# A change to a kernel

A Trainium2 kernel in Tile. Each change is traced through the code before it is run; then its result is given, and at the end why.

## The inputs

From the reference program:

~~~python
kernel_name = 'mk_prb_d2_jaxref_r8_587b2d'
~~~

The reference program's inputs, by name, type and shape:

~~~text
L0_attn_query: float32 [4, 1024, 128]
L0_attn_key: float32 [4, 256, 128]
L0_attn_value: float32 [4, 256, 128]
L0_attn_in_proj_weight: float32 [384, 128]
L0_attn_out_proj_weight: float32 [128, 128]
L0_ffn_w_gate: float32 [352, 128]
L0_ffn_w_up: float32 [352, 128]
L0_ffn_w_down: float32 [128, 352]
L1_attn_Wq: float32 [128, 128]
L1_attn_Wk: float32 [128, 128]
L1_attn_Wv: float32 [128, 128]
L1_attn_Wo: float32 [128, 128]
L1_attn_bo: float32 [128]
L1_attn_Wconv: float32 [128, 128, 3]
L1_ffn_gate_w: float32 [128, 8]
L1_ffn_bias: float32 [8]
L1_ffn_up_w: float32 [8, 128, 512]
L1_ffn_up_b: float32 [8, 512]
L1_ffn_down_w: float32 [8, 512, 128]
L1_ffn_down_b: float32 [8, 128]
L1_ffn_sw_up: float32 [128, 512]
L1_ffn_sb_up: float32 [512]
L1_ffn_sw_down: float32 [512, 128]
L1_ffn_sb_down: float32 [128]
~~~

## The kernel

This version passes the check below. Parts that the changes do not touch are left out, as marked.

~~~python
from contextlib import ExitStack
import concourse.bass as bass
import concourse.tile as tile
from concourse import mybir
from concourse._compat import with_exitstack
from concourse.masks import make_identity
F32 = mybir.dt.float32
I32 = mybir.dt.int32
BF = mybir.dt.bfloat16
AF = mybir.ActivationFunctionType
ALU = mybir.AluOpType
AX = mybir.AxisListType
PSUM = bass.MemoryType.PSUM
P = 128
NEG = -1e30
EPS = 1e-5
class Stream:
    def __init__(self, gen, total):
        self.gen, self.total, self.done, self.live = gen, total, 0.0, True
    def step(self):
        try:
            self.done += next(self.gen) or 0.0
        except StopIteration:
            self.live = False
def weave(*streams):
    streams = [s for s in streams if s is not None]
    while True:
        live = [s for s in streams if s.live]
        if not live:
            return
        min(live, key=lambda s: s.done / s.total).step()
@with_exitstack
def block_kernel(ctx: ExitStack, tc: tile.TileContext, a: dict, out: bass.AP):
    nc = tc.nc
    x_in = a["L0_attn_query"]
    B, T, E = x_in.shape
    H = 16
    D = E // H
    G = 4
    NT = T // P
# ... lines 41 to 58 stand in the diff
    count = [0]
    def mk(pool, shape, dtype, tag):
        count[0] += 1
        return pool.tile(shape, dtype, tag=tag, name=f"{tag}_{count[0]}")
    def const(shape, dtype, tag):
        return mk(cp, shape, dtype, tag)
    def big():
        return mk(p_big, [P, 2, 512], F32, "big")
    def misc():
        return mk(p_misc, [P, 512], F32, "misc")
    ident = const([P, P], F32, "ident")
    make_identity(nc, ident)
    identb = const([P, P], BF, "identb")
    nc.vector.tensor_copy(identb, ident)
    def mask(tag, width, base, step, cm):
        m = const([P, width], BF, tag)
        nc.gpsimd.memset(m, 0.0)
        nc.gpsimd.affine_select(
            out=m, in_=m, pattern=[[step, width]], compare_op=ALU.is_ge,
            fill=NEG, base=base, channel_multiplier=cm,
        )
        return m
    m0_q = mask("m0_q", P, 0, -1, 1)
    m1_q = [mask(f"m1_q{r}", 48, r, -3, 1) for r in range(3)]
    eps_c = const([P, NT, 1], F32, "eps_c")
# ... lines 84 to 91 stand in the diff
    VW = D + 1
    vaugs = []
    for layer, nkt in ((0, NT), (1, -(-TK1 // P))):
        pair = []
        for i in range(2):
            v = const([P, nkt, H * VW + 32], F32, f"vaug{layer}{i}")
            nc.vector.memset(v, 0.0)
            nc.vector.memset(
                v[:, :, : H * VW].rearrange("p j (h r) -> p j h r", r=VW)[:, :, :, D : D + 1], 1.0
            )
            pair.append(v)
        vaugs.append(pair)
    NSQ, NSK = 4, 3
    sqs, sks = [], []
    for i in range(NSQ):
        t_ = const([P, G, 512], BF, f"sq{i}")
        nc.vector.memset(t_, 0.0)
        sqs.append(t_)
    for i in range(NSK):
        t_ = const([P, G, T], BF, f"sk{i}")
        nc.vector.memset(t_, 0.0)
        nc.vector.memset(t_[96:99], 1.0)
        sks.append(t_)
    def load_x(b):
        x = const([P, NT, E], F32, f"x{b}")
        nc.sync.dma_start(out=x, in_=x_in[b].rearrange("(t p) e -> p t e", p=P))
        return x
    xs = [load_x(b) for b in range(B)]
    nat_in = mk(ring, [P, 3, E], F32, "ring")
    nc.sync.dma_start(out=nat_in, in_=a["L0_attn_in_proj_weight"].rearrange("(s p) e -> p s e", p=P))
    nat_wg = mk(ring, [P, 3, E], F32, "ring")
    nat_wu = mk(ring, [P, 3, E], F32, "ring")
    for nat, src in ((nat_wg, a["L0_ffn_w_gate"]), (nat_wu, a["L0_ffn_w_up"])):
        nc.sync.dma_start(out=nat[:, 0:2, :], in_=src[0:256, :].rearrange("(s p) e -> p s e", p=P))
# ... lines 126 to 153 stand in the diff
        return ps[:cols, :rows]
    def plain_w(tag, src):
        w = const([P, E], F32, tag)
        nc.vector.tensor_copy(w, transposed(src, P, P))
        return w
    def quant(dst, src, npart, nb):
        sc = mk(w2, [P, nb], F32, "qsc")[:npart]
        rs = mk(w2, [P, nb], F32, "qrs")[:npart]
        m = mk(w1, [P, nb, 16], F32, "qm")[:npart]
        mi = m.bitcast(I32)
        nc.vector.tensor_reduce(sc, src, axis=AX.X, op=ALU.max, apply_absolute_value=True)
        nc.vector.tensor_scalar(sc, sc, 1.0 / 6.0, 1e-12, ALU.mult, ALU.max)
        nc.vector.reciprocal(rs, sc)
        nc.vector.tensor_scalar(rs, rs, 1.0 - 2.0**-22, None, ALU.mult)
        nc.vector.tensor_tensor(dst, src, rs.unsqueeze(2).to_broadcast([npart, nb, 16]), ALU.mult)
        nc.vector.tensor_scalar(
            mi, dst.bitcast(I32), 0x7F800000, 0x00400000, ALU.bitwise_and, ALU.bitwise_or
        )
        nc.vector.tensor_scalar(m, m, 1.5, None, ALU.max)
        nc.vector.scalar_tensor_tensor(dst, dst, 2.0**-22, m, ALU.mult, ALU.add)
        nc.vector.tensor_tensor(dst, dst, m, ALU.subtract)
        nc.vector.scalar_tensor_tensor(
            dst, dst, 2.0**22, sc.unsqueeze(2).to_broadcast([npart, nb, 16]), ALU.mult, ALU.mult
        )
    def blocks(ap):
        return ap.rearrange("p (n k) -> p n k", k=16)
# ... lines 180 to 182 left out
    wgu = [const([P, INTER], F32, "wg"), const([P, INTER], F32, "wu")]
    for w, nat in zip(wgu, (nat_wg, nat_wu)):
        r = INTER - 256
        full = blocks(nat[:, 0:2, :].rearrange("p s e -> p (s e)"))
        quant(full, full, P, 16)
        quant(blocks(nat[:r, 2, :]), blocks(nat[:r, 2, :]), r, 8)
        for s, (i0, n) in enumerate(ICH):
            nc.scalar.copy(w[:, i0 : i0 + n], transposed(nat[:n, s, :], n, P))
    wd = const([P, len(ICH), E], F32, "wd")
    quant(blocks(nat_wd), blocks(nat_wd), P, INTER // 16)
    for s, (i0, n) in enumerate(ICH):
        nc.scalar.copy(wd[:n, s, :], transposed(nat_wd[:, i0 : i0 + n], P, n))
    def load_nat(name):
        nat = mk(ring, [P, E], F32, "ring")
# ... lines 197 to 201 left out
    wv1 = plain_w("wv1", load_nat("L1_attn_Wv"))
    wo1 = plain_w("wo1", load_nat("L1_attn_Wo"))
    nat_conv = mk(ring, [P, E, 3], F32, "ring")
    nc.sync.dma_start(out=nat_conv, in_=a["L1_attn_Wconv"])
# ... lines 206 to 222 stand in the diff
            nc.vector.bn_aggr(mv[:, t, :], st[:, t, :])
        nc.gpsimd.tensor_tensor(rstd, mv[:, :, 1:2], eps_c, ALU.add)
        nc.gpsimd.tensor_tensor(rstd, rstd, mhalf, ALU.pow)
        for t in range(NT):
            nc.vector.tensor_scalar(
                xn[:, t, :], x[:, t, :], mv[:, t, 0:1], rstd[:, t, :], ALU.subtract, ALU.mult
            )
        return xn
    def transpose_tokens(dst, src):
        for q in range(NT // 4):
            ps = misc()
            for t in range(4):
# ... lines 235 to 248 stand in the diff
            self.tk = TK1 if layer else T
            self.vis = Causal1() if layer else Causal0()
            self.vaug = vaugs[layer][b % 2]
            self.sk = {}
            self.ons = None
        def project(self, wq, wk, wv, srcq, srck):
# ... lines 255 to 279 stand in the diff
                for s_, (j, kp) in enumerate(kts):
                    nc.tensor.matmul(
                        ps[:kp, s_ * P : (s_ + 1) * P], srck[:, j * P : j * P + kp], wv,
                        start=True, stop=True,
                    )
                for kp in (P, kts[-1][1]) if kts[-1][1] < P else (P,):
                    some = [(s_, j) for s_, (j, n) in enumerate(kts) if n == kp]
                    s0, j1, n = some[0][0], some[0][1], len(some)
                    nc.vector.tensor_copy(
                        self.vaug[:kp, j1 : j1 + n, : H * VW].rearrange(
                            "p j (h r) -> p j h r", r=VW
                        )[:, :, :, 0:D],
                        ps[:kp, s0 * P : (s0 + n) * P].rearrange("p (j h d) -> p j h d", h=H, d=D),
                    )
                yield 1
    class Causal0:
        def by_query(self, i):
            return (i + 1) * P, i * P, m0_q
        def by_key(self, c):
            for j in range(4 * c + 4):
                q0 = max(c * 512, j * P)
                yield j, P, q0, P if j >= 4 * c else 0, 0, -1
    class Causal1:
# ... lines 303 to 315 left out
    class Unit:
        def __init__(self, ph, g, c):
            self.ph, self.g, self.c = ph, g, c
        def load(self):
            ph, g, c = self.ph, self.g, self.c
# ... lines 321 to 344 left out
        def maxima(self):
            sq, sk, c = self.sq, self.sk, self.c
            neg = mk(w2, [P, G, 4], F32, "neg")
            for t in range(4):
                kc, k0, m = self.ph.vis.by_query(4 * c + t)
                nh = 4 if kc <= 256 else 2 if kc <= 512 else 1
                for h0 in range(0, G, nh):
# ... lines 352 to 358 left out
                    for hh in range(nh):
                        h = h0 + hh
                        lhs = sq[:96, h, t * P : (t + 1) * P]
                        for n0 in range(0, kc, 512):
                            n1 = min(n0 + 512, kc)
# ... lines 364 to 370 left out
                    nc.vector.tensor_reduce(
                        neg[:, h0 : h0 + nh, t : t + 1], pv_[:, :, :kc],
                        axis=AX.X, op=ALU.max, negate=True,
# ... lines 374 to 377 left out
            flat = neg.rearrange("p h t -> p (h t)")
# ... lines 379 to 391 left out
        def weighted(self):
            ph, g, c, sq, sk = self.ph, self.g, self.c, self.sq, self.sk
            pv = mk(p_pv, [P, 512], F32, "pv")
            keys = list(ph.vis.by_key(c))
            def front(key):
                j, kp, q0, w, base, cm = key
# ... lines 398 to 400 left out
                for h0 in range(0, G, nh):
# ... lines 402 to 405 left out
                    for hh in range(nh):
                        nc.tensor.matmul(
                            ps[:kp, hh, :n], sk[:, h0 + hh, j * P : j * P + kp],
                            sq[:, h0 + hh, q0 - c * 512 : 512], start=True, stop=True,
                        )
                    nc.scalar.activation(pr[:kp, :, :n], ps[:kp, :, :n], AF.Exp, scale=SCALE)
                    if w:
                        nc.gpsimd.affine_select(
                            out=pr[:kp, :, :w], in_=pr[:kp, :, :w], pattern=[[0, nh], [1, w]],
                            compare_op=ALU.is_ge, fill=0.0, base=base, channel_multiplier=cm,
                        )
                    out_ += [pr[:, hh, :] for hh in range(nh)]
                    yield nh * n
                queue.append((key, out_))
            def back(key, prs):
                j, kp, q0, w, base, cm = key
                n = (c + 1) * 512 - q0
                for h in range(G):
                    h9 = (g * G + h) * VW
                    nc.tensor.matmul(
                        pv[32 * h : 32 * h + 32, q0 - c * 512 : 512],
                        ph.vaug[:kp, j, h9 : h9 + 32], prs[h][:kp, :n],
# ... lines 428 to 430 left out
            for key in keys:
                yield from front(key)
                if len(queue) > 1:
                    back(*queue.pop(0))
            while queue:
                back(*queue.pop(0))
# ... lines 437 to 443 stand in the diff
                    ps[:, t * P : (t + 1) * P], osb[:, t * P : (t + 1) * P], ident
                )
            v = ps.rearrange("p (t h r) -> p t h r", r=32, h=G)
            rs = mk(w2, [P, 4, G, 1], F32, "rsum")
            nc.vector.reciprocal(rs, v[:, :, :, D : D + 1])
            nc.vector.tensor_tensor(
                ph.ons[:, 4 * c : 4 * c + 4, 4 * g : 4 * g + 4, :],
                v[:, :, :, 0:D], rs.to_broadcast([P, 4, G, D]), ALU.mult,
            )
            yield 0
            if g == G - 1:
                self.finish()
        def finish(self):
            ph, c = self.ph, self.c
            wo = wo1 if ph.layer else wo0
            x = xs[ph.b]
            ps = misc()
            for t in range(4):
                nc.tensor.transpose(
                    ps[:, t * P : (t + 1) * P],
                    ph.ons[:, 4 * c + t, :, :].rearrange("p h d -> p (h d)"), ident,
                )
            oT = mk(w2, [P, 512], F32, "osb")
            nc.scalar.copy(oT, ps)
            ps = misc()
            for t in range(4):
                nc.tensor.matmul(
                    ps[:, t * P : (t + 1) * P], oT[:, t * P : (t + 1) * P], wo, start=True, stop=True
                )
# ... lines 473 to 479 stand in the diff
        yield from transpose_tokens(xnT, xn)
# ... lines 481 to 506 stand in the diff
            yield 1
            for t in (tp, tp + 1):
                ps = misc()
                hq = mk(w2, [P, len(ICH), P], F32, "hq")
                for s, (i0, n) in enumerate(ICH):
                    nc.tensor.transpose(ps[:n, s * P : (s + 1) * P], hh[:, t % 2, i0 : i0 + n], ident)
                full = INTER // P
                nc.scalar.copy(hq[:, :full, :], ps[:, : full * P].rearrange("p (s q) -> p s q", q=P))
                n = ICH[-1][1]
                nc.scalar.copy(hq[:n, full, :], ps[:n, full * P : (full + 1) * P])
                ps = misc()
                for s, (i0, n) in enumerate(ICH):
                    nc.tensor.matmul(
                        ps[:, :E], hq[:n, s, :], wd[:n, s, :], start=s == 0, stop=s == len(ICH) - 1
# ... lines 521 to 536 stand in the diff
        x3 = xnT[:, : 3 * n].rearrange("p (n r) -> p n r", r=3)
        for r in range(3):
            nc.tensor.matmul(ps[:, :n], wconv[:, r, :], x3[:, :, r], start=r == 0, stop=r == 2)
        nc.vector.tensor_copy(kt[:, 0:1], xnT[:, 0:1])
# ... lines 541 to 645 stand in the diff
    order = [ph0[0], ph0[1], ph1[0], ph0[2], ph1[1], ph0[3], ph1[2], ph1[3]]
    units = [Unit(ph, g, c) for ph in order for g in range(G) for c in range(NC)]
    N, LEAD, U = len(units), 2, G * NC
    where = {id(ph): i * U for i, ph in enumerate(order)}
# ... lines 650 to 673 stand in the diff
            best = None
            for s in main:
                if s.live and (best is None or s.done / s.total < best[0]):
                    best = (s.done / s.total, s)
            for n0, n1, s in side:
                if s.live:
                    f = s.done / s.total * (n1 - n0 + 1) - (n - n0)
                    if (f < 1.0 or n >= n1) and (best is None or f < best[0]):
                        best = (f, s)
# ... lines 683 to 692 stand in the diff
    import concourse.bacc as _bacc
    import concourse.tile as _tile
    from concourse import mybir as _mybir
    from concourse.bass_utils import run_bass_kernel_spmd as _run
    nc = _bacc.Bacc("TRN2", target_bir_lowering=False, num_devices=1)
    arrays, args = {}, {}
# ... lines 699 to 709 stand in the diff
        block_kernel(tc, args, out)
    r = _run(nc, [arrays], core_ids=[0])
    return r.results[0]["out_0_dram"]
~~~

## The check

Each version is built for the chip and then run in the instruction-level simulator with its race detector on. The run must end, and the outputs must be finite and agree with the reference within bounds. A version can fail by a data race, a semaphore race, a deadlock, NaN or inf, wrong values, a read of memory that it has not written, or a refusal by the build. The simulator fills memory that was never written with NaN and refuses most reads of bytes that still belong to an earlier tile. Tile gives a tile its slot at its first write; tiles of one tag take their slots in the order in which the code first writes them, while other ready work may be reordered; a deadlock over slots is found when the kernel is built.

## Change 1, to the kernel above

~~~diff
--- before.py
+++ after.py
@@ -41,18 +41,26 @@
     NC = T // 512
     INTER = a["L0_ffn_w_gate"].shape[0]
     TK1 = (T - 3) // 3 + 2
-    NE = a["L1_ffn_up_w"].shape[0]
-    IE = a["L1_ffn_up_w"].shape[2]
+    NE = a["L1_ffn_gate_w"].shape[1]
+    IE = a["L1_ffn_sw_up"].shape[1]
     NI = IE // P
     ICH = [(i, min(P, INTER - i)) for i in range(0, INTER, P)]
     SCALE = float(D) ** -0.5
+    WROW = a["wall"].shape[1]
+    GROUPS = [(0, 1), (2, 3)]
+    ntiles = lambda nb: (2 * T * nb + NE * (P - 1)) // P
+    MAXT = max(ntiles(len(g_)) for g_ in GROUPS)
     cp = ctx.enter_context(tc.tile_pool(name="const", bufs=1))
     w1 = ctx.enter_context(tc.tile_pool(name="w1", bufs=1))
     w2 = ctx.enter_context(tc.tile_pool(name="w2", bufs=2))
     ring = ctx.enter_context(tc.tile_pool(name="ring", bufs=4))
-    wst = ctx.enter_context(tc.tile_pool(name="wst", bufs=B))
-    dram = ctx.enter_context(tc.tile_pool(name="dram", bufs=2, space=bass.MemoryType.DRAM))
-    dramw = ctx.enter_context(tc.tile_pool(name="dramw", bufs=B, space=bass.MemoryType.DRAM))
+    xk = ctx.enter_context(tc.tile_pool(name="xk", bufs=2))
+    spl = ctx.enter_context(tc.tile_pool(name="spl", bufs=6))
+    gp = ctx.enter_context(tc.tile_pool(name="gp", bufs=1))
+    wring = ctx.enter_context(tc.tile_pool(name="wring", bufs=5))
+    hring = ctx.enter_context(tc.tile_pool(name="hring", bufs=4))
+    dram = ctx.enter_context(tc.tile_pool(name="dram", bufs=3, space=bass.MemoryType.DRAM))
+    dram1 = ctx.enter_context(tc.tile_pool(name="dram1", bufs=1, space=bass.MemoryType.DRAM))
     p_big = ctx.enter_context(tc.tile_pool(name="p_big", bufs=3, space=PSUM))
     p_misc = ctx.enter_context(tc.tile_pool(name="p_misc", bufs=1, space=PSUM))
     p_pv = ctx.enter_context(tc.tile_pool(name="p_pv", bufs=1, space=PSUM))
@@ -84,8 +92,19 @@
     nc.gpsimd.memset(eps_c, EPS)
     mhalf = const([P, NT, 1], F32, "mhalf")
     nc.gpsimd.memset(mhalf, -0.5)
-    ones_row = const([1, P], F32, "ones_row")
-    nc.gpsimd.memset(ones_row, 1.0)
+    ones_b = const([P, P], BF, "ones_b")
+    nc.vector.memset(ones_b, 1.0)
+    below = const([P, P], BF, "below")
+    nc.gpsimd.affine_select(
+        out=below, in_=ones_b, pattern=[[1, P]], compare_op=ALU.is_gt,
+        fill=0.0, base=0, channel_multiplier=-1,
+    )
+    zrow = const([P, 1, P], F32, "zrow")
+    nc.vector.memset(zrow, 0.0)
+    iota_p = const([P, 1], F32, "iota_p")
+    nc.gpsimd.iota(iota_p, [[0, 1]], base=0, channel_multiplier=1, allow_small_or_imprecise_dtypes=True)
+    iota_j = const([P, MAXT], F32, "iota_j")
+    nc.gpsimd.iota(iota_j, [[1, MAXT]], base=0, channel_multiplier=0, allow_small_or_imprecise_dtypes=True)
     rev = const([P, NT, NE], F32, "rev")
     for e in range(NE):
         nc.gpsimd.memset(rev[:, :, e : e + 1], float(NE - e))
@@ -126,28 +145,18 @@
         nc.sync.dma_start(out=nat[: INTER - 256, 2, :], in_=src[256:INTER, :])
     nat_wd = mk(ring, [P, INTER], F32, "ring")
     nc.sync.dma_start(out=nat_wd, in_=a["L0_ffn_w_down"])
-    upw = const([P, NE + 1, IE], F32, "upw")
-    downw = const([P, NE + 1, NI, E], F32, "downw")
-    nc.gpsimd.dma_start(out=upw[:, NE, :], in_=a["L1_ffn_sw_up"])
-    nc.gpsimd.dma_start(out=downw[:, NE, :, :], in_=a["L1_ffn_sw_down"].rearrange("(c p) h -> p c h", p=P))
-    for e in range(0, NE, 4):
-        nc.gpsimd.dma_start(
-            out=upw[:, e : e + 4, :], in_=a["L1_ffn_up_w"][e : e + 4].rearrange("e h i -> h e i")
-        )
-    for e in range(0, NE, 4):
-        nc.gpsimd.dma_start(
-            out=downw[:, e : e + 4, :, :].rearrange("p e c h -> p (e c) h"),
-            in_=a["L1_ffn_down_w"][e : e + 4].rearrange("e (c p) h -> p (e c) h", p=P),
-        )
+    s_up = const([P, IE], F32, "s_up")
+    s_down = const([P, NI, E], F32, "s_down")
+    nc.gpsimd.dma_start(out=s_up, in_=a["L1_ffn_sw_up"])
+    nc.gpsimd.dma_start(out=s_down, in_=a["L1_ffn_sw_down"].rearrange("(c p) h -> p c h", p=P))
     gate_w = const([P, NE], F32, "gate_w")
     nc.sync.dma_start(out=gate_w, in_=a["L1_ffn_gate_w"])
-    gate_b = const([1, NE], F32, "gate_b")
-    nc.sync.dma_start(out=gate_b, in_=a["L1_ffn_bias"].unsqueeze(0))
+    gate_b = const([NE, 1], F32, "gate_b")
+    nc.sync.dma_start(out=gate_b, in_=a["L1_ffn_bias"].unsqueeze(1))
     bo_bc = const([P, E], F32, "bo_bc")
     nc.sync.dma_start(out=bo_bc, in_=a["L1_attn_bo"].unsqueeze(0).to_broadcast([P, E]))
-    db9 = const([NE + 1, E], F32, "db9")
-    nc.sync.dma_start(out=db9[0:NE, :], in_=a["L1_ffn_down_b"])
-    nc.sync.dma_start(out=db9[NE : NE + 1, :], in_=a["L1_ffn_sb_down"].unsqueeze(0))
+    sb_bc = const([P, E], F32, "sb_bc")
+    nc.sync.dma_start(out=sb_bc, in_=a["L1_ffn_sb_down"].unsqueeze(0).to_broadcast([P, E]))
     def transposed(src, rows, cols):
         ps = misc()
         nc.tensor.transpose(ps[:cols, :rows], src, ident[:rows, :rows])
@@ -206,17 +215,15 @@
     wconv = const([P, 3, E], F32, "wconv")
     for r in range(3):
         nc.vector.tensor_copy(wconv[:, r, :], transposed(nat_conv[:, :, r], P, P))
-    NB = (NE + 1) * NI
-    nat_ub = mk(ring, [NB, P], F32, "ring")
-    nc.sync.dma_start(out=nat_ub[0 : NE * NI, :], in_=a["L1_ffn_up_b"].rearrange("e (c p) -> (e c) p", p=P))
-    nc.sync.dma_start(out=nat_ub[NE * NI : NB, :], in_=a["L1_ffn_sb_up"].rearrange("(c p) -> c p", p=P))
-    upb = const([P, NB], F32, "upb")
-    nc.vector.tensor_copy(upb, transposed(nat_ub, NB, P))
-    def layernorm(x):
+    nat_ub = mk(ring, [NI, P], F32, "ring")
+    nc.sync.dma_start(out=nat_ub, in_=a["L1_ffn_sb_up"].rearrange("(c p) -> c p", p=P))
+    s_ub = const([P, NI], F32, "s_ub")
+    nc.vector.tensor_copy(s_ub, transposed(nat_ub, NI, P))
+    def layernorm(x, pool, tag):
         st = mk(w1, [P, NT, 6], F32, "lnst")
         mv = mk(w1, [P, NT, 2], F32, "lnmv")
         rstd = mk(w1, [P, NT, 1], F32, "lnrs")
-        xn = mk(w2, [P, NT, E], F32, "xn")
+        xn = mk(pool, [P, NT, E], F32, tag)
         for t in range(NT):
             nc.vector.bn_stats(st[:, t, :], x[:, t, :])
         for t in range(NT):
@@ -235,14 +242,15 @@
                 nc.tensor.transpose(ps[:, t * P : (t + 1) * P], src[:, 4 * q + t, :], ident)
             nc.scalar.copy(dst[:, q * 512 : (q + 1) * 512], ps)
             yield 1
-    def split3(ps, n, tag):
-        s = mk(w1, [P, 3, T], BF, tag)
-        r = mk(w1, [P, T], F32, "resid")
-        nc.scalar.copy(s[:, 0, :n], ps)
-        nc.vector.tensor_tensor(r[:, :n], ps, s[:, 0, :n], ALU.subtract)
-        nc.scalar.copy(s[:, 1, :n], r[:, :n])
-        nc.vector.tensor_tensor(s[:, 2, :n], r[:, :n], s[:, 1, :n], ALU.subtract)
-        return s
+    def split3(ps, n, dst, parts):
+        r = mk(w1, [P, 512], F32, "resid")[:, :n]
+        sp = [mk(spl, [P, 512], BF, "spl")[:, :n] for _ in range(3)]
+        nc.scalar.copy(sp[0], ps)
+        nc.vector.tensor_tensor(r, ps, sp[0], ALU.subtract)
+        nc.scalar.copy(sp[1], r)
+        nc.vector.tensor_tensor(sp[2], r, sp[1], ALU.subtract)
+        for i in range(parts):
+            nc.sync.dma_start(out=dst(i), in_=sp[i % 3])
     class Phase:
         def __init__(self, layer, b):
             self.layer, self.b = layer, b
@@ -255,25 +263,15 @@
             tk = self.tk
             self.drq = mk(dram, [H, 3, D, T], BF, "drq")
             self.drk = mk(dram, [H, 5, D, T], BF, "drk")
-            ps = big()
-            for c in range(NC):
-                nc.tensor.matmul(
-                    ps[:, c, :], wq, srcq[:, c * 512 : (c + 1) * 512], start=True, stop=True
-                )
-            s = split3(ps.rearrange("p c n -> p (c n)"), T, "qsplit")
-            for i in range(3):
-                nc.sync.dma_start(out=self.drq[:, i], in_=s[:, i, :])
-            yield 1
-            ps = big()
-            for c0 in range(0, tk, 512):
-                n = min(512, tk - c0)
-                nc.tensor.matmul(
-                    ps[:, c0 // 512, :n], wk, srck[:, c0 : c0 + n], start=True, stop=True
-                )
-            s = split3(ps.rearrange("p c n -> p (c n)")[:, :tk], tk, "ksplit")
-            for i in range(5):
-                nc.sync.dma_start(out=self.drk[:, i, :, :tk], in_=s[:, i % 3, :tk])
-            yield 1
+            for w, src, n_all, dr, parts in (
+                (wq, srcq, T, self.drq, 3), (wk, srck, tk, self.drk, 5)
+            ):
+                for c0 in range(0, n_all, 512):
+                    n = min(512, n_all - c0)
+                    ps = misc()
+                    nc.tensor.matmul(ps[:, :n], w, src[:, c0 : c0 + n], start=True, stop=True)
+                    split3(ps[:, :n], n, lambda i: dr[:, i, :, c0 : c0 + n], parts)
+                    yield 1
             for j0 in range(0, tk, 512):
                 ps = misc()
                 kts = [(j, min(P, tk - j * P)) for j in range(j0 // P, min(j0 // P + 4, -(-tk // P)))]
@@ -437,7 +435,7 @@
             osb = mk(w2, [P, 512], F32, "osb")
             nc.scalar.copy(osb, pv)
             if ph.ons is None:
-                ph.ons = mk(w2, [P, NT, H, D], F32, "on")
+                ph.ons = mk(w1, [P, NT, H, D], F32, "on")
             ps = misc()
             for t in range(4):
                 nc.tensor.transpose(
@@ -473,7 +471,7 @@
             xc = x[:, 4 * c : 4 * c + 4, :].rearrange("p t e -> p (t e)")
             nc.vector.tensor_tensor(xc, xc, ps, ALU.add)
     def before0(ph, state):
-        xn = layernorm(xs[ph.b])
+        xn = layernorm(xs[ph.b], w2, "xn")
         state["xn"] = xn
         yield 1
         xnT = mk(w2, [P, T], F32, "xnT")
@@ -481,26 +479,25 @@
         yield from ph.project(wq0, wk0, wv0, xnT, xnT)
     def ffn0(b, state):
         x, xn = xs[b], state["xn"]
-        xq = mk(w1, [P, NT, E], F32, "xq")
         flat = blocks(xn.rearrange("p t e -> p (t e)"))
-        quant(blocks(xq.rearrange("p t e -> p (t e)")), flat, P, T // 16)
+        for i in range(2):
+            half = flat[:, i * T // 32 : (i + 1) * T // 32, :]
+            quant(half, half, P, T // 32)
         yield 1
         xqT = mk(w2, [P, T], F32, "xnT")
-        yield from transpose_tokens(xqT, xq)
+        yield from transpose_tokens(xqT, xn)
         for tp in range(0, NT, 2):
-            hh = mk(w2, [P, 2, INTER], F32, "hh")
+            hh = mk(w1, [P, 2, INTER], F32, "hh")
             for t in (tp, tp + 1):
                 ps = big()
                 for s in range(2):
                     nc.tensor.matmul(
                         ps[:, s, :INTER], xqT[:, t * P : (t + 1) * P], wgu[s], start=True, stop=True
                     )
-                sg = mk(w2, [P, INTER], F32, "sg")
-                nc.scalar.activation(sg, ps[:, 0, :INTER], AF.Tanh, scale=0.5)
-                nc.vector.scalar_tensor_tensor(sg, sg, 1.0, ps[:, 0, :INTER], ALU.add, ALU.mult)
-                nc.vector.scalar_tensor_tensor(
-                    hh[:, t % 2, :], sg, 0.5, ps[:, 1, :INTER], ALU.mult, ALU.mult
-                )
+                h = hh[:, t % 2, :]
+                nc.scalar.activation(h, ps[:, 0, :INTER], AF.Tanh, scale=0.5)
+                nc.vector.scalar_tensor_tensor(h, h, 1.0, ps[:, 0, :INTER], ALU.add, ALU.mult)
+                nc.vector.scalar_tensor_tensor(h, h, 0.5, ps[:, 1, :INTER], ALU.mult, ALU.mult)
                 yield 1
             hb = blocks(hh.rearrange("p t i -> p (t i)"))
             quant(hb, hb, P, 2 * INTER // 16)
@@ -521,16 +518,15 @@
                     )
                 nc.vector.tensor_tensor(x[:, t, :], x[:, t, :], ps[:, :E], ALU.add)
                 yield 1
-    def before1(ph, state):
+    def before1(ph, state, grp):
         x = xs[ph.b]
-        xn = layernorm(x)
+        xn = layernorm(x, xk, "xn2")
+        state["xn2"] = xn
         nc.gpsimd.tensor_tensor(x, x, bo_bc.unsqueeze(1).to_broadcast([P, NT, E]), ALU.add)
         yield 1
         xnT = mk(w2, [P, T], F32, "xnT")
         yield from transpose_tokens(xnT, xn)
         state["xn2T"] = xnT
-        state["xd"] = mk(dramw, [P, T], F32, "xd")
-        nc.sync.dma_start(out=state["xd"], in_=xnT)
         kt = mk(w1, [P, TK1], F32, "ktmp")
         ps = misc()
         n = TK1 - 1
@@ -541,105 +537,236 @@
         nc.vector.tensor_copy(kt[:, 1:TK1], ps[:, :n])
         yield 1
         yield from ph.project(wq1, wk1, wv1, xnT, kt)
-        yield from routing(state)
-    def routing(state):
+        yield from grp.route(ph.b, xnT)
+    class Group:
+        def __init__(self, batches):
+            self.batches = batches
+            self.nt = nt = NT * len(batches)
+            self.tiles = ntiles(len(batches))
+            self.o = mk(gp, [P, 2, nt, NE], F32, "g_o")
+            self.w = mk(gp, [P, 2, nt, 1], F32, "g_w")
+            self.m = mk(gp, [P, nt + 1, NE], BF, "g_m")
+            nc.gpsimd.memset(self.m[:, nt, :], 0.0)
+            self.xs = mk(dram1, [self.tiles * P, E], F32, f"xs{batches[0]}")
+            self.ys = mk(dram1, [self.tiles * P, E], F32, f"ys{batches[0]}")
+            nc.gpsimd.dma_start(
+                out=self.xs.rearrange("(t p) e -> p t e", p=P),
+                in_=zrow.to_broadcast([P, self.tiles, E]),
+            )
+        def route(self, b, xnT):
+            t0 = NT * self.batches.index(b)
+            ps = big()
+            for c in range(NC):
+                nc.tensor.matmul(
+                    ps[:NE, c, :], gate_w, xnT[:, c * 512 : (c + 1) * 512], start=True, stop=True
+                )
+            sT = mk(w2, [P, T], F32, "xnT")[:NE]
+            nc.scalar.activation(
+                sT, ps[:NE].rearrange("p c n -> p (c n)"), AF.Sigmoid, bias=gate_b
+            )
+            ps = misc()
+            for t in range(NT):
+                nc.tensor.transpose(
+                    ps[:, t * NE : (t + 1) * NE], sT[:, t * P : (t + 1) * P], ident[:NE, :NE]
+                )
+            shape = [P, NT, NE]
+            s = mk(w1, shape, F32, "rt_s")
+            nc.vector.tensor_copy(s, ps[:, : NT * NE].rearrange("p (t e) -> p t e", e=NE))
+            yield 1
+            m1, m2 = (self.w[:, k, t0 : t0 + NT, :] for k in range(2))
+            o1, o2 = (self.o[:, k, t0 : t0 + NT, :] for k in range(2))
+            top = mk(w1, [P, NT, 1], F32, "rt_top")
+            s2 = mk(w1, shape, F32, "rt_s2")
+            def first_largest(dst, m, v):
+                nc.vector.tensor_reduce(m, v, axis=AX.X, op=ALU.max)
+                nc.vector.tensor_tensor(dst, v, m.to_broadcast(shape), ALU.is_equal)
+                nc.vector.tensor_tensor(dst, dst, rev, ALU.mult)
+                nc.vector.tensor_reduce(top, dst, axis=AX.X, op=ALU.max)
+                nc.vector.tensor_tensor(dst, dst, top.to_broadcast(shape), ALU.is_equal)
+            first_largest(o1, m1, s)
+            nc.vector.scalar_tensor_tensor(s2, o1, -4.0, s, ALU.mult, ALU.add)
+            first_largest(o2, m2, s2)
+            nc.vector.tensor_tensor(self.m[:, t0 : t0 + NT, :], o1, o2, ALU.add)
+            nc.vector.scalar_tensor_tensor(top, m1, 1e-6, m2, ALU.add, ALU.add)
+            nc.vector.reciprocal(top, top)
+            nc.vector.tensor_tensor(m1, m1, top, ALU.mult)
+            nc.vector.tensor_tensor(m2, m2, top, ALU.mult)
+            yield 1
+        def plan(self):
+            nt, nj = self.nt, self.tiles
+            ps = misc()[:, : (nt + 1) * NE].rearrange("p (t e) -> p t e", e=NE)
+            nc.tensor.matmul(ps, below, self.m, start=True, stop=False)
+            for t in range(nt):
+                nc.tensor.matmul(
+                    ps[:, t + 1 :, :], ones_b,
+                    self.m[:, t : t + 1, :].to_broadcast([P, nt - t, NE]),
+                    start=False, stop=t == nt - 1,
+                )
+            yield 1
+            ni = mk(w1, [P, NE], I32, "pl_ni")
+            nf = mk(w1, [P, NE], F32, "pl_nf")
+            en = mk(w1, [P, 1, NE], F32, "pl_en")
+            nc.vector.tensor_scalar(ni, ps[:, nt, :], float(P - 1), None, ALU.add)
+            nc.vector.tensor_scalar(ni, ni, 7, None, ALU.arith_shift_right)
+            nc.vector.tensor_copy(nf, ni)
+            nc.vector.tensor_copy(en[:, :, 0], nf[:, 0:1])
+            for e in range(1, NE):
+                nc.vector.tensor_tensor(en[:, :, e], en[:, :, e - 1], nf[:, e : e + 1], ALU.add)
+            st = mk(w1, [P, 1, NE], F32, "pl_st")
+            nc.vector.tensor_tensor(st[:, 0, :], en[:, 0, :], nf, ALU.subtract)
+            slot = mk(w1, [P, nt, NE], F32, "pl_slot")
+            nc.vector.scalar_tensor_tensor(
+                slot, st.to_broadcast([P, nt, NE]), float(P), ps[:, :nt, :], ALU.mult, ALU.add
+            )
+            self.rows = mk(gp, [P, 2, nt], I32, "g_rows")
+            row = mk(w1, [P, nt, 1], F32, "pl_row")
+            for k in range(2):
+                nc.vector.tensor_tensor(self.o[:, k], self.o[:, k], slot, ALU.mult)
+                nc.vector.tensor_reduce(row, self.o[:, k], axis=AX.X, op=ALU.add)
+                nc.vector.tensor_copy(self.rows[:, k, :], row[:, :, 0])
+            cmp = mk(w1, [P, MAXT, NE], F32, "ktmp")[:, :nj]
+            ex = mk(w1, [P, MAXT, 1], F32, "pl_ex")[:, :nj]
+            nc.vector.tensor_tensor(
+                cmp, iota_j[:, :nj].unsqueeze(2).to_broadcast([P, nj, NE]),
+                en.to_broadcast([P, nj, NE]), ALU.is_ge,
+            )
+            nc.vector.tensor_reduce(ex, cmp, axis=AX.X, op=ALU.add)
+            nc.vector.tensor_scalar(ex, ex, float(NE - 1), float(P), ALU.min, ALU.mult)
+            self.wrows = mk(gp, [P, MAXT], I32, "g_wrows")
+            nc.vector.tensor_scalar(self.wrows[:, :nj], ex[:, :, 0], iota_p, None, ALU.add)
+            yield 1
+        def scatter(self, states):
+            for bi, b in enumerate(self.batches):
+                xn = states[b]["xn2"]
+                for t in range(NT):
+                    for k in range(2):
+                        i = nc.gpsimd.indirect_dma_start(
+                            out=self.xs,
+                            out_offset=bass.IndirectOffsetOnAxis(
+                                ap=self.rows[:, k, bi * NT + t : bi * NT + t + 1], axis=0
+                            ),
+                            in_=xn[:, t, :], in_offset=None,
+                        )
+                        tc.declare_no_dep(i.ins, group=f"sc{self.batches[0]}", reason="no two tokens share a row")
+                        tc.add_to_no_dep_group(f"sc{self.batches[0]}", i.ins)
+                    if t % 4 == 3:
+                        yield 1
+        def experts(self):
+            for j0 in range(0, self.tiles, 4):
+                nj = min(4, self.tiles - j0)
+                xg = mk(w2, [P, 4, E], F32, "xg")
+                nc.sync.dma_start(
+                    out=xg[:, :nj, :],
+                    in_=self.xs[j0 * P : (j0 + nj) * P].rearrange("(t p) e -> p t e", p=P),
+                )
+                ws = []
+                for j in range(j0, j0 + nj):
+                    w = mk(wring, [P, WROW], F32, "wexp")
+                    nc.gpsimd.indirect_dma_start(
+                        out=w, out_offset=None, in_=a["wall"],
+                        in_offset=bass.IndirectOffsetOnAxis(ap=self.wrows[:, j : j + 1], axis=0),
+                    )
+                    ws.append(w)
+                ps = misc()
+                for t in range(nj):
+                    nc.tensor.transpose(ps[:, t * P : (t + 1) * P], xg[:, t, :], ident)
+                xT = mk(w2, [P, 4, P], F32, "xgT")
+                nc.vector.tensor_copy(
+                    xT[:, :nj, :], ps[:, : nj * P].rearrange("p (t n) -> p t n", n=P)
+                )
+                yield 1
+                hs = []
+                for t0 in range(0, nj, 2):
+                    pu = big()
+                    for t in range(t0, min(t0 + 2, nj)):
+                        for c in range(NI):
+                            nc.tensor.matmul(
+                                pu[:, t - t0, c * P : (c + 1) * P],
+                                ws[t][:, c * P : (c + 1) * P], xT[:, t, :], start=True, stop=True,
+                            )
+                        h = mk(hring, [P, NI, P], F32, "hact")
+                        for c in range(NI):
+                            nc.scalar.activation(
+                                h[:, c, :], pu[:, t - t0, c * P : (c + 1) * P], AF.Gelu,
+                                bias=ws[t][:, 2 * IE + c : 2 * IE + c + 1],
+                            )
+                        hs.append(h)
+                ps = misc()
+                y = mk(w2, [P, 4, E], F32, "xg")
+                for t in range(nj):
+                    for c in range(NI):
+                        nc.tensor.matmul(
+                            ps[:, t * P : (t + 1) * P], hs[t][:, c, :],
+                            ws[t][:, IE + c * P : IE + (c + 1) * P],
+                            start=c == 0, stop=c == NI - 1,
+                        )
+                    nc.vector.tensor_tensor(
+                        y[:, t, :], ps[:, t * P : (t + 1) * P], ws[t][:, 2 * IE + NI :], ALU.add
+                    )
+                nc.sync.dma_start(
+                    out=self.ys[j0 * P : (j0 + nj) * P].rearrange("(t p) e -> p t e", p=P),
+                    in_=y[:, :nj, :],
+                )
+                yield 1
+        def combine(self, b, state):
+            x, acc = xs[b], state["acc"]
+            bi = self.batches.index(b)
+            for t in range(NT):
+                for k in range(2):
+                    yk = mk(w2, [P, E], F32, "yk")
+                    i = bi * NT + t
+                    nc.gpsimd.indirect_dma_start(
+                        out=yk, out_offset=None, in_=self.ys,
+                        in_offset=bass.IndirectOffsetOnAxis(ap=self.rows[:, k, i : i + 1], axis=0),
+                    )
+                    nc.vector.scalar_tensor_tensor(
+                        acc[:, t, :], yk, self.w[:, k, i, :], acc[:, t, :], ALU.mult, ALU.add
+                    )
+                if t % 2 == 1:
+                    yield 1
+            mx = mk(w1, [P, NT, 1], F32, "mx")
+            nc.vector.tensor_reduce(mx, acc, axis=AX.X, op=ALU.max, apply_absolute_value=True)
+            nc.vector.tensor_scalar(mx, mx, 0.1, 1e-6, ALU.mult, ALU.add)
+            nc.vector.reciprocal(mx, mx)
+            nc.vector.tensor_scalar(mx, mx, 0.1, None, ALU.mult)
+            for t in range(NT):
+                nc.vector.scalar_tensor_tensor(
+                    acc[:, t, :], acc[:, t, :], mx[:, t, :], x[:, t, :], ALU.mult, ALU.add
+                )
+            nc.sync.dma_start(out=out[b].rearrange("(t p) e -> p t e", p=P), in_=acc)
+            yield 1
+    def shared(state):
         xnT = state["xn2T"]
-        ps = misc()
-        for t in range(NT):
-            dst = ps[:, t * NE : (t + 1) * NE]
-            nc.tensor.matmul(dst, xnT[:, t * P : (t + 1) * P], gate_w, start=True, stop=False)
-            nc.tensor.matmul(dst, ones_row, gate_b, start=False, stop=True)
-        shape = [P, NT, NE]
-        s = mk(w1, shape, F32, "rt_s")
-        nc.scalar.activation(s, ps[:, : NT * NE].rearrange("p (t e) -> p t e", e=NE), AF.Sigmoid)
-        m1 = mk(w1, [P, NT, 1], F32, "rt_m1")
-        m2 = mk(w1, [P, NT, 1], F32, "rt_m2")
-        top = mk(w1, [P, NT, 1], F32, "rt_top")
-        o1 = mk(w1, shape, F32, "rt_o1")
-        o2 = mk(w1, shape, F32, "rt_o2")
-        s2 = mk(w1, shape, F32, "rt_s2")
-        def first_largest(dst, m, v):
-            nc.vector.tensor_reduce(m, v, axis=AX.X, op=ALU.max)
-            nc.vector.tensor_tensor(dst, v, m.to_broadcast(shape), ALU.is_equal)
-            nc.vector.tensor_tensor(dst, dst, rev, ALU.mult)
-            nc.vector.tensor_reduce(top, dst, axis=AX.X, op=ALU.max)
-            nc.vector.tensor_tensor(dst, dst, top.to_broadcast(shape), ALU.is_equal)
-        first_largest(o1, m1, s)
-        nc.vector.scalar_tensor_tensor(s2, o1, -4.0, s, ALU.mult, ALU.add)
-        first_largest(o2, m2, s2)
-        nc.vector.tensor_tensor(o1, o1, o2, ALU.add)
-        nc.vector.tensor_tensor(o1, o1, s, ALU.mult)
-        nc.vector.scalar_tensor_tensor(m1, m1, 1e-6, m2, ALU.add, ALU.add)
-        nc.vector.reciprocal(m1, m1)
-        w9 = mk(wst, [P, NT, NE + 1], F32, "w9")
-        nc.gpsimd.memset(w9[:, :, NE : NE + 1], 1.0)
-        nc.vector.tensor_tensor(w9[:, :, 0:NE], o1, m1.to_broadcast(shape), ALU.mult)
-        ps = big()
-        for t in range(NT):
-            nc.tensor.transpose(
-                ps[: NE + 1, t // 4, (t % 4) * P : (t % 4 + 1) * P], w9[:, t, :], ident
+        acc = mk(w2, [P, NT, E], F32, "acc")
+        state["acc"] = acc
+        for c2 in range(NC):
+            hs = []
+            for i0 in range(0, NI, 2):
+                ps = big()
+                for i in range(2):
+                    nc.tensor.matmul(
+                        ps[:, i, :], s_up[:, (i0 + i) * P : (i0 + i + 1) * P],
+                        xnT[:, c2 * 512 : (c2 + 1) * 512], start=True, stop=True,
+                    )
+                for i in range(2):
+                    h = mk(hring, [P, NI, P], F32, "hact").rearrange("p c n -> p (c n)")
+                    nc.scalar.activation(
+                        h, ps[:, i, :], AF.Gelu, bias=s_ub[:, i0 + i : i0 + i + 1]
+                    )
+                    hs.append(h)
+            yield 1
+            ps = misc()
+            for t in range(4):
+                for i in range(NI):
+                    nc.tensor.matmul(
+                        ps[:, t * P : (t + 1) * P], hs[i][:, t * P : (t + 1) * P],
+                        s_down[:, i, :], start=i == 0, stop=i == NI - 1,
+                    )
+            nc.vector.tensor_tensor(
+                acc[:, 4 * c2 : 4 * c2 + 4, :], ps.rearrange("p (t e) -> p t e", e=E),
+                sb_bc.unsqueeze(1).to_broadcast([P, 4, E]), ALU.add,
             )
-        w9T = mk(w1, [P, T], F32, "resid")[: NE + 1]
-        nc.vector.tensor_copy(w9T, ps[: NE + 1].rearrange("p c n -> p (c n)"))
-        drw = mk(dramw, [NE + 1, T], F32, "drw")
-        nc.sync.dma_start(out=drw, in_=w9T)
-        state["w9"], state["w9T"] = w9, drw
-        yield 1
-    def experts(b, state):
-        x, w9 = xs[b], state["w9"]
-        xnT = mk(w2, [P, T], F32, "xnT")
-        nc.sync.dma_start(out=xnT, in_=state["xd"])
-        w9T = mk(w1, [P, T], F32, "resid")[: NE + 1]
-        nc.sync.dma_start(out=w9T, in_=state["w9T"])
-        acc = mk(w2, [P, NT, E], F32, "xn")
-        for e in [NE, *range(NE)]:
-            hs = []
-            for ic in range(NI):
-                ps = big()
-                for c in range(NC):
-                    nc.tensor.matmul(
-                        ps[:, c, :], upw[:, e, ic * P : (ic + 1) * P],
-                        xnT[:, c * 512 : (c + 1) * 512], start=True, stop=True,
-                    )
-                h = mk(ring, [P, T], F32, "ring")
-                col = e * NI + ic
-                nc.scalar.activation(
-                    h, ps.rearrange("p c n -> p (c n)"), AF.Gelu, bias=upb[:, col : col + 1]
-                )
-                hs.append(h)
-                yield 1
-            ps = big()
-            po = ps.rearrange("p c (t e) -> p (c t) e", e=E)
-            for t in range(NT):
-                for ic in range(NI):
-                    nc.tensor.matmul(
-                        po[:, t, :], hs[ic][:, t * P : (t + 1) * P], downw[:, e, ic, :],
-                        start=ic == 0, stop=ic == NI - 1 and e < NE,
-                    )
-                if e == NE:
-                    nc.tensor.matmul(
-                        po[:, t, :], w9T[:, t * P : (t + 1) * P], db9, start=False, stop=True
-                    )
-                if t % 4 == 3:
-                    yield 1
-            if e == NE:
-                nc.vector.tensor_copy(acc, po)
-            else:
-                for t in range(NT):
-                    nc.vector.scalar_tensor_tensor(
-                        acc[:, t, :], po[:, t, :], w9[:, t, e : e + 1], acc[:, t, :], ALU.mult, ALU.add
-                    )
             yield 1
-        mx = mk(w1, [P, NT, 1], F32, "mx")
-        nc.vector.tensor_reduce(mx, acc, axis=AX.X, op=ALU.max, apply_absolute_value=True)
-        nc.vector.tensor_scalar(mx, mx, 0.1, 1e-6, ALU.mult, ALU.add)
-        nc.vector.reciprocal(mx, mx)
-        nc.vector.tensor_scalar(mx, mx, 0.1, None, ALU.mult)
-        for t in range(NT):
-            nc.vector.scalar_tensor_tensor(
-                acc[:, t, :], acc[:, t, :], mx[:, t, :], x[:, t, :], ALU.mult, ALU.add
-            )
-        nc.sync.dma_start(out=out[b].rearrange("(t p) e -> p t e", p=P), in_=acc)
     st0, st1 = [{} for _ in range(B)], [{} for _ in range(B)]
     ph0 = [Phase(0, b) for b in range(B)]
     ph1 = [Phase(1, b) for b in range(B)]
@@ -650,24 +777,51 @@
     fillers = []
     def filler(n0, n1, gen, total):
         fillers.append((n0, n1, Stream(gen, float(total))))
+    groups = []
     for b in range(1, B):
         w = where[id(ph0[b])]
-        filler(max(0, w - 7), w - 2, before0(ph0[b], st0[b]), 7)
+        filler(max(0, w - 7), w - 2, before0(ph0[b], st0[b]), 9)
     for b in range(B):
         w = where[id(ph0[b])]
         filler(w, w + 7, ffn0(b, st0[b]), 23)
-        w = where[id(ph1[b])]
-        filler(w - 6 if b < 3 else w - 6, w - 2, before1(ph1[b], st1[b]), 10)
+    def group_of(b):
+        for g_ in groups:
+            if b in g_.batches:
+                return g_
+        groups.append(Group(next(bs for bs in GROUPS if b in bs)))
+        return groups[-1]
+    def block1(b):
+        yield from before1(ph1[b], st1[b], group_of(b))
+        yield from shared(st1[b])
+    def plan(bs):
+        grp = group_of(bs[0])
+        yield from grp.plan()
+        yield from grp.scatter(st1)
+    def experts(bs):
+        yield from group_of(bs[0]).experts()
+    def combine(b):
+        yield from group_of(b).combine(b, st1[b])
+    for b in range(B):
+        w0 = where[id(ph0[b])] + 10
+        filler(w0, min(where[id(ph1[b])] - 2, w0 + 5), block1(b), 14)
+    filler(25, 26, plan((0, 1)), 6)
+    filler(27, 45, experts((0, 1)), 20)
+    filler(43, 46, combine(0), 5)
+    filler(46, 48, combine(1), 5)
+    filler(55, 55, plan((2, 3)), 6)
+    filler(56, 65, experts((2, 3)), 20)
+    filler(66, 66, combine(2), 5)
+    filler(67, 67, combine(3), 5)
     for _ in before0(ph0[0], st0[0]):
         pass
     units[0].load()
-    for n in range(N + LEAD):
+    for n in range(N + LEAD + 2):
         if n + 1 < N:
             units[n + 1].load()
         main = []
         if n < N:
             main.append(Stream(units[n].maxima(), units[n].max_total()))
-        if n >= LEAD:
+        if LEAD <= n < N + LEAD:
             main.append(Stream(units[n - LEAD].weighted(), units[n - LEAD].exp_total()))
         side = [f for f in fillers if f[0] <= n and f[2].live]
         while True:
@@ -683,10 +837,10 @@
             if best is None:
                 break
             best[1].step()
-    for b in range(B):
-        for _ in experts(b, st1[b]):
-            pass
+    for n0, n1, s in fillers:
+        assert not s.live and s.done == s.total, (n0, n1, s.done, s.total)
 _UNUSED = ("L0_attn_key", "L0_attn_value")
+_STACKED = ("L1_ffn_up_w", "L1_ffn_down_w", "L1_ffn_up_b", "L1_ffn_down_b")
 _OUT = ((4, 1024, 128), "float32")
 def kernel(**inputs):
     import numpy as _np
@@ -699,11 +853,28 @@
     for name, v in inputs.items():
         if name in _UNUSED:
             continue
+        if name in _STACKED:
+            continue
         v = _np.ascontiguousarray(v)
         arrays[f"in_{name}_dram"] = v
         args[name] = nc.dram_tensor(
             f"in_{name}_dram", v.shape, _mybir.dt.from_np(v.dtype), kind="ExternalInput"
         ).ap()
+    uw, dw, ub, db = (_np.asarray(inputs[n]) for n in _STACKED)
+    ne, h, i = uw.shape
+    wall = _np.concatenate(
+        [
+            uw.reshape(ne, h, 128, i // 128).transpose(0, 1, 3, 2).reshape(ne * 128, i),
+            dw.reshape(ne * 128, i // 128 * h),
+            ub.reshape(ne * 128, i // 128),
+            _np.repeat(db, 128, axis=0),
+        ],
+        axis=1,
+    )
+    arrays["in_wall_dram"] = wall
+    args["wall"] = nc.dram_tensor(
+        "in_wall_dram", wall.shape, _mybir.dt.from_np(wall.dtype), kind="ExternalInput"
+    ).ap()
     shape, dtype = _OUT
     out = nc.dram_tensor("out_0_dram", shape, _mybir.dt.from_np(_np.dtype(dtype)), kind="ExternalOutput").ap()
     with _tile.TileContext(nc) as tc:
~~~

### Trace

1. Hunks in order.
- Pools and sizes: `wst` and `dramw` go. `xk`(2), `spl`(6), `gp`(1), `wring`(5), `hring`(4) and `dram1` come, and `dram` goes from 2 to 3. `w2` stays at 2, `p_misc` at 1 and `p_big` at 3.
- Constants: `ones_b`, `below`, `zrow`, `iota_p`, `iota_j`.
- Weights: `upw`/`downw` give way to `s_up`, `s_down`, `s_ub`, `sb_bc`, and `gate_b` becomes [NE,1].
- `layernorm` takes a pool and tag. `split3` works on 512 columns. `project` uses `misc()` and not `big()`.
- `on` moves to `w1`. `ffn0` works in place, with `hh` in `w1`.
- `before1` keeps `xn2` and calls `grp.route`.
- `Group`: `route`, `plan`, `scatter`, `experts`, `combine`. `shared` writes tag `acc` in `w2`.
- Schedule: new fillers and a closing assert. Host: `wall` is built.

2. Sizes. `_OUT` gives B=4, T=1024, E=128, so NT=8 and NC=2, and U = G*NC = 8. TK1 = 1021//3+2 = 342. In `shared`, `hact` [P,NI,P] is flattened and written from `ps[:, i, :]`, 512 wide, so NI=4 and IE=512. With NE=8, two batches give (4096+1016)//128 = 39 tiles, that is ten trips of 4, the last of 3. Two yields each make 20, which agrees with `experts((0, 1)), 20`.

3. `wall` layout. Is the permutation of the hidden index the same in all parts? Up column c*128+p holds i = p*4+c. Down row p, block c, holds i = p*4+c. The bias at row p, column c, is the same i. The width is 512+512+4+128 = 1156, and `ws[t][:, 2 * IE + NI :]` has 128 columns. Consistent; with `ex*128 + iota_p`, row e*128+p is fetched.

4. `plan` accumulation. The first matmul has `start=True` over (16+1)*8 = 136 columns of one bank; the later ones add, with `stop` at t=15. The Trainium skill's PSUM page says that such a first matmul clears the bank's bits and that later ones accumulate on columns already set; all 136 were set. Correct. `below` keeps q > p, so lhsT gives the count of earlier tokens.

5. `split3`. Three `spl` tiles per call and six slots: at most two calls are live, and the stores read them straight away. The lambda's `dr` and `c0` are used inside the call, before they change. No fault. In `ffn0`, `quant(half, half, ...)` is in place as the weight calls are; `h` as both input and output of elementwise ops has the same pattern.

6. When do the streams run? `order` puts ph0 at 0, 8, 24, 40 and ph1 at 16, 32, 48, 56. So `block1` runs: b=0 from 10 to 14; b=1 from 18 to 23; b=2 from 34 to min(46,39)=39; b=3 from 50 to 54. `experts((0,1))` runs from 27 to 45, `combine(0)` from 43, `combine(1)` from 46.

7. Yields of `block1`: 1+2+1 in `before1`, 2+1+1 in `project`, 2 in `route`, 4 in `shared`: 14, as declared. Step 11 makes the first `hact` tiles and step 12 writes `acc` for c2=0.

8. Tag `acc`: `acc = mk(w2, [P, NT, E], F32, "acc")`, two slots. Trip b=0 (by n=14) takes slot 0. Trip b=1 (by n=23) takes slot 1. Trip b=2 writes its third tile in step 12. For that step f = 11*6/14-(n-34), which is 0.71 at n=38 and 1.71 at n=37, so it falls at n=38. Who frees a slot? The last accessor of acc(0) is `nc.sync.dma_start(out=out[b]..., in_=acc)` at the end of `combine(0)`, and `f[0] <= n` keeps it from n=43 on. So acc(2) waits for work coded later.

9. Is that only a reordering which the scheduler can absorb? The first write of acc(2) is `nc.vector.tensor_tensor(acc[:, 4 * c2 ...], ps.rearrange(...), sb_bc..., ALU.add)`, and it reads `ps = misc()`. That is the only PSUM slot of tag `misc`, filled by the matmuls just before. It is held until this add has run, and the add cannot run before acc(0) or acc(1) is released.

10. What must `combine(0)` have first? It gathers from `self.ys`. `experts` writes that tensor in all ten trips. At n=38 the experts stream has f = done*0.95-11, so it stops once f reaches 1: done is 13 of 20, six trips complete and the seventh half done. Trip 7's second half begins `ps = misc()` for the down projection, and trips 8 to 10 use `misc` twice each. All are first written after the tile of step 9 in code order. Nothing can overtake within the tag.

11. The cycle: acc(2) needs acc(0) released by `combine(0)`; its gather needs rows of `ys` from trips 7 to 10; those need the `misc` slot; the slot needs the add into acc(2). acc(1) is no way out: its release is in `combine(1)`, which reads the same `ys`. The gather's rows are known only at run time, so it depends on the whole tensor.

12. `hring`, as a second place. At n=39 `block1(2)` has done=12, f=0.143, and `experts` done=13, f=0.35. So `shared` makes four `hact` tiles (then f=0.571), and `experts` makes its four next. These wait for readers in `shared` that write a later `misc` tile, while the experts' earlier `misc` tile needs their `hact`. A second cycle, independent of `acc`.

13. `g_w`, bufs=1: `route(2)` writes the second group's weights while `combine(0)` and `combine(1)` have yet to read the first's. The wait alone holds no `misc` tile at that point, so it is weaker than the other two. `g_o` and `g_m` are last used in `plan` at 25 to 26, before 34. `xn2`, two slots: `scatter` for (0,1) is coded before n=34. That one closes.

14. Remaining: scatter rows within a group are unique by construction, padding rows are zeroed from `zrow`, and the scatter's opt-out from dependencies names only its group members. The `below` and `iota` writes precede their reads. The SBUF total cannot be formed from printed lines, but about 36 KiB of expert weights leave while `wring` brings 23120 bytes and `xk` 8192.

15. Weighing: the arithmetic of the new routing holds up. The slot cycle over `acc` and `misc` follows from the fixed code order, on every schedule, and is reached ahead of the `hact` cycle. The forecast is a deadlock over slots, found when the kernel is built.

Verdict before the run: it deadlocks (chance of passing: 4 in 100).

### Result

The version deadlocked.

~~~text
DeadlockException: Deadlock detected!
Tile g_m_1729_7670 (needed by I-7671, InstMemset from kernel.py::549) is waiting for a slot of tag 'g_m' of pool 'gp' (bufs=1); all of that tag's slots are held by g_m_596_2510.
Tile xnT_741_3115 (needed by I-3116, InstActivation from kernel.py::564) is waiting for a slot of tag 'xnT' of pool 'w2' (bufs=2); all of that tag's slots are held by xnT_503_2114, xnT_610_2580.
If the tiles on a line above must be live at the same time, raise bufs= for their tag or give some of them another tag.
  line 880, in kernel: with _tile.TileContext(nc) as tc:
~~~

## Trying a fix

Both `xnT` slots are held when `route` writes `sT` at line 564: `xnT_610` is `before1(0)`'s, kept for `shared`; `xnT_503` fits `ffn0(1)`'s `xqT`. `ffn0(1)` runs n=8..15, and `route` comes at n=12. The rest of `ffn0(1)` needs `misc` to empty its single `hh`, but `route`'s earlier `misc` tile waits for `sT`. The new `sT` line closes the cycle. `g_m_1729` waits for `g_m_596`, whose readers in `plan` are stuck behind it. `sT` needs a slot never held by later code: tag `xn` has one during every `block1`, at no space. Steps 8 to 13's waits need mending too: `shared(2)` must follow `combine(0)` and the experts, and `g_w` needs two slots.

~~~diff
--- before.py
+++ after.py
@@ -545,5 +545,5 @@
             self.tiles = ntiles(len(batches))
             self.o = mk(gp, [P, 2, nt, NE], F32, "g_o")
-            self.w = mk(gp, [P, 2, nt, 1], F32, "g_w")
+            self.w = mk(w2, [P, 2, nt, 1], F32, "g_w")
             self.m = mk(gp, [P, nt + 1, NE], BF, "g_m")
             nc.gpsimd.memset(self.m[:, nt, :], 0.0)
@@ -561,5 +561,5 @@
                     ps[:NE, c, :], gate_w, xnT[:, c * 512 : (c + 1) * 512], start=True, stop=True
                 )
-            sT = mk(w2, [P, T], F32, "xnT")[:NE]
+            sT = mk(w2, [P, T], F32, "xn")[:NE]
             nc.scalar.activation(
                 sT, ps[:NE].rearrange("p c n -> p (c n)"), AF.Sigmoid, bias=gate_b
@@ -793,5 +793,6 @@
     def block1(b):
         yield from before1(ph1[b], st1[b], group_of(b))
-        yield from shared(st1[b])
+        if b != 2:
+            yield from shared(st1[b])
     def plan(bs):
         grp = group_of(bs[0])
@@ -804,9 +805,10 @@
     for b in range(B):
         w0 = where[id(ph0[b])] + 10
-        filler(w0, min(where[id(ph1[b])] - 2, w0 + 5), block1(b), 14)
+        filler(w0, min(where[id(ph1[b])] - 2, w0 + 5), block1(b), 10 if b == 2 else 14)
     filler(25, 26, plan((0, 1)), 6)
     filler(27, 45, experts((0, 1)), 20)
     filler(43, 46, combine(0), 5)
     filler(46, 48, combine(1), 5)
+    filler(47, 49, shared(st1[2]), 4)
     filler(55, 55, plan((2, 3)), 6)
     filler(56, 65, experts((2, 3)), 20)
~~~

At most one `xn` tile lives beside `sT`. `shared(2)` at 47 to 49 finds `acc(0)` released by 46 and the experts finished by 45. Its `xnT` then lives until 49, beside `before0(3)` and later `ffn0(3)`: two in all. The totals stay 10 and 4. The second `g_w` slot costs 128 bytes. `plan` keeps `misc` over a yield, but its readers need nothing blocked. Left-out lines, the space total and the untested scatter opt-out remain risks; passing is likelier than not. Chance of passing: 70 in 100.

The patched version produced NaN or inf.

~~~text
NonfiniteError: ys0_598_2513 has 896 nan elements, 5.46875% of the runs that the gather moves
~~~

### A second try, on top of the first

The run shows that the first fault is gone and that it hid another. A gather from `ys0` meets 896 NaN elements; that is 5.46875% of 16384, or seven rows of 128. Tile takes a read's dependencies from the writes coded before it. By the end of n=42 the experts stream has done 17 of 20: eight trips have stored `ys`, the last two have not. The line `filler(43, 46, combine(0), 5)` starts `combine(0)` at n=43, at f=0 against the experts' 0.15, so its first gathers precede those stores and can read rows from 4096 on unwritten. Steps 10 and 11 took those stores for ones that the gather waits for. All trips must be coded before n=43. Ending `experts((0, 1))` at 42 supplies that; `experts((2, 3))` already ends before `combine(2)`.

~~~diff
--- before.py
+++ after.py
@@ -807,5 +807,5 @@
         filler(w0, min(where[id(ph1[b])] - 2, w0 + 5), block1(b), 10 if b == 2 else 14)
     filler(25, 26, plan((0, 1)), 6)
-    filler(27, 45, experts((0, 1)), 20)
+    filler(27, 42, experts((0, 1)), 20)
     filler(43, 46, combine(0), 5)
     filler(46, 48, combine(1), 5)
~~~

The stream drains at n=42, so every store to `ys0` is coded before the first gather from n=43 on, and Tile orders the gathers behind them. `scatter` ends at 26, before the experts start. No `shared` overlaps the experts' new window, so `hact` and `acc` keep their order, and space is unchanged. What remains open is the numerical outcome and left-out lines; passing is clearly likelier than failing. Chance of passing: 86 in 100.

The patched version passed the check.

The run confirms that both faults are gone from the check; the patched version was not run on a chip. It cures the faults, giving up the overlap of `combine(0)` and `shared(2)` with the experts. No run tested the `shared(2)` or `g_w` hunk alone, so "`g_w` needs two slots" is unproven: step 13 shows a wait, not a ring. "All trips must be coded before n=43" binds only while `combine(0)` starts there; a later start would also do.

## Why change 1 failed

A slot passes on only when its holder's last access can run, and tiles of one tag are first written in code order, so a tile that a stream keeps for later steps can block one needed sooner. Before the change, `routing` took no `xnT` tile and `experts` reloaded the activations from `xd`. A read waits only for writes coded before it; the old `experts` summed into `acc`, with no gather to run ahead.

On a chip. The build stops while the instructions are being ordered, so no program exists and nothing reaches a chip.

The trace in hindsight. The deadlock in the message came by another cause. The omission decided it: step 1 lists `route` without its `xnT` tile, and no step counts that tag's holders, so step 15 ranks only `acc` and `hact`.

The counts of step 8 (0.71 at n=38) and step 10 (13 of 20), and those of step 12 (0.143, 0.571, 0.35), hold. Both rings follow from the code but come later and are not in the message; no run tested either alone. The patched version avoids both by its schedule.

Steps 10 and 11 are wrong in one point: the first gathers of `combine(0)` are coded before the stores of trips 9 and 10 and do not wait for them. The `acc` ring still closes through trips 7 and 8. The same point hid the second fault, which the first try's run showed.

Step 13's `g_m` reading stands. The patched version keeps step 14's scatter opt-out unchanged and passes with it.

To carry over. When a change adds a tile to a tag, cuts its slots or keeps a tile longer inside interleaved streams, list every holder of that tag at that moment and check that one of them can be released by work that does not itself wait, through the order of any tag, for the new tile. Then check that every read of a shared tensor is coded after all the writes that it needs.
